# Column-tiled x-projection with a folding matmul, and the setup buffers that go with it

A Trainium2 kernel in raw Bass, reviewed for correctness before it was run.

## The reference

~~~python
import numpy as np
import jax
import jax.numpy as jnp
def _softmax(x, axis=-1):
    return jax.nn.softmax(x, axis=axis)
def _gelu(x):
    return jax.nn.gelu(x, approximate=True)
def _silu(x):
    return jax.nn.silu(x)
def _sigmoid(x):
    return jax.nn.sigmoid(x)
def _layernorm(x, axis=-1, eps=1e-05):
    m = jnp.mean(x, axis=axis, keepdims=True)
    v = jnp.var(x, axis=axis, keepdims=True)
    return (x - m) / jnp.sqrt(v + eps)
def _scatter_add(tgt, idx, src, axis=0):
    return tgt.at[idx].add(src)
def _segment_sum(src, seg, n):
    return jax.ops.segment_sum(src, seg, n)
kernel_name = 'mk_seq_preln_d1_jaxref_r4_0067f9'
def setup_inputs(seed: int=0):
    np.random.seed(seed)
    _w = jnp.asarray
    def _L0_attn_setup():
        import jax, jax.numpy as jnp
        import numpy as np
        D_MODEL = 256
        D_STATE = 16
        D_CONV = 4
        EXPAND = 2
        D_INNER = D_MODEL * EXPAND
        BATCH = 4
        SEQ_LEN = 1024
        def _silu(v):
            return v * jax.nn.sigmoid(v)
        key = jax.random.key(seed)
        ks = jax.random.split(key, 6)
        def rn(k, shape, scale):
            return jax.random.normal(k, shape, dtype=jnp.float32) * scale
        x = rn(ks[0], (BATCH, SEQ_LEN, D_MODEL), 1.0)
        in_proj_w = rn(ks[1], (2 * D_INNER, D_MODEL), D_MODEL ** (-0.5))
        conv_w = rn(ks[2], (D_INNER, 1, D_CONV), D_CONV ** (-0.5))
        conv_b = rn(ks[3], (D_INNER,), 0.02)
        x_proj_w = rn(ks[4], (2 * D_STATE + 1, D_INNER), D_INNER ** (-0.5))
        A_log = jnp.log(jnp.arange(1, D_STATE + 1, dtype=jnp.float32))
        D = jnp.ones((D_INNER,), jnp.float32)
        out_proj_w = rn(ks[5], (D_MODEL, D_INNER), D_INNER ** (-0.5))
        return dict(x=x, in_proj_w=in_proj_w, conv_w=conv_w, conv_b=conv_b, x_proj_w=x_proj_w, A_log=A_log, D=D, out_proj_w=out_proj_w)
    _L0_attn_in = _L0_attn_setup()
    def _L0_ffn_setup():
        import jax, jax.numpy as jnp
        import numpy as np
        D_MODEL = 256
        EXPANSION = 4
        D_HIDDEN = D_MODEL * EXPANSION
        NUM_STAGES = int(np.log2(D_HIDDEN))
        def butterfly(y, weights, dim):
            lead = y.shape[:-1]
            for stage in range(weights.shape[0]):
                s = 2 ** stage
                nb = dim // (2 * s)
                yr = y.reshape(*lead, nb, 2, s)
                a = yr[..., 0, :]
                b = yr[..., 1, :]
                w = weights[stage].reshape(nb, s, 2, 2)
                na = w[..., 0, 0] * a + w[..., 0, 1] * b
                nb2 = w[..., 1, 0] * a + w[..., 1, 1] * b
                y = jnp.stack([na, nb2], axis=-2).reshape(*lead, dim)
            return y
        key = jax.random.key(seed)
        ks = jax.random.split(key, 6)
        B, S = (4, 512)
        x = jax.random.normal(ks[0], (B, S, D_MODEL), jnp.float32)
        W_exp = jax.random.normal(ks[1], (D_MODEL, D_HIDDEN), jnp.float32) * 0.02
        b_exp = jnp.zeros((D_HIDDEN,), jnp.float32)
        up_weights = jax.random.normal(ks[2], (NUM_STAGES, D_HIDDEN // 2, 2, 2), jnp.float32) * 0.02
        up_bias = jnp.zeros((D_HIDDEN,), jnp.float32)
        down_weights = jax.random.normal(ks[3], (NUM_STAGES, D_HIDDEN // 2, 2, 2), jnp.float32) * 0.02
        W_con = jax.random.normal(ks[4], (D_HIDDEN, D_MODEL), jnp.float32) * 0.02
        b_con = jnp.zeros((D_MODEL,), jnp.float32)
        down_bias = jnp.zeros((D_MODEL,), jnp.float32)
        return dict(x=x, W_exp=W_exp, b_exp=b_exp, up_weights=up_weights, up_bias=up_bias, down_weights=down_weights, W_con=W_con, b_con=b_con, down_bias=down_bias)
    _L0_ffn_in = _L0_ffn_setup()
    _d = {'L0_attn_x': _L0_attn_in['x'], 'L0_attn_in_proj_w': _L0_attn_in['in_proj_w'], 'L0_attn_conv_w': _L0_attn_in['conv_w'], 'L0_attn_conv_b': _L0_attn_in['conv_b'], 'L0_attn_x_proj_w': _L0_attn_in['x_proj_w'], 'L0_attn_A_log': _L0_attn_in['A_log'], 'L0_attn_D': _L0_attn_in['D'], 'L0_attn_out_proj_w': _L0_attn_in['out_proj_w'], 'L0_ffn_W_exp': _L0_ffn_in['W_exp'], 'L0_ffn_b_exp': _L0_ffn_in['b_exp'], 'L0_ffn_up_weights': _L0_ffn_in['up_weights'], 'L0_ffn_up_bias': _L0_ffn_in['up_bias'], 'L0_ffn_down_weights': _L0_ffn_in['down_weights'], 'L0_ffn_W_con': _L0_ffn_in['W_con'], 'L0_ffn_b_con': _L0_ffn_in['b_con'], 'L0_ffn_down_bias': _L0_ffn_in['down_bias']}
    _x0 = _d['L0_attn_x']
    _d['L0_attn_x'] = jax.random.normal(jax.random.fold_in(jax.random.key(seed), 1), (2, 2048, 256), dtype=_x0.dtype)
    del _x0
    return _d
def reference(L0_attn_x, L0_attn_in_proj_w, L0_attn_conv_w, L0_attn_conv_b, L0_attn_x_proj_w, L0_attn_A_log, L0_attn_D, L0_attn_out_proj_w, L0_ffn_W_exp, L0_ffn_b_exp, L0_ffn_up_weights, L0_ffn_up_bias, L0_ffn_down_weights, L0_ffn_W_con, L0_ffn_b_con, L0_ffn_down_bias):
    def _L0_attn_ref(x, in_proj_w, conv_w, conv_b, x_proj_w, A_log, D, out_proj_w):
        import jax, jax.numpy as jnp
        import numpy as np
        D_MODEL = 256
        D_STATE = 16
        D_CONV = 4
        EXPAND = 2
        D_INNER = D_MODEL * EXPAND
        BATCH = 4
        SEQ_LEN = 1024
        def _silu(v):
            return v * jax.nn.sigmoid(v)
        b, l, _ = x.shape
        xz = jnp.einsum('bld,ed->ble', x, in_proj_w)
        x_inner, z = jnp.split(xz, 2, axis=-1)
        xc = jnp.transpose(x_inner, (0, 2, 1))
        xc = jax.lax.conv_general_dilated(xc, conv_w, window_strides=(1,), padding=[(D_CONV - 1, 0)], feature_group_count=D_INNER, dimension_numbers=('NCH', 'OIH', 'NCH'))
        xc = xc + conv_b[None, :, None]
        x_conv = _silu(jnp.transpose(xc, (0, 2, 1)))
        x_dbl = jnp.einsum('bld,ed->ble', x_conv, x_proj_w)
        delta = jax.nn.softplus(x_dbl[..., 0])
        B_ssm = x_dbl[..., 1:D_STATE + 1]
        C_ssm = x_dbl[..., D_STATE + 1:]
        A = -jnp.exp(A_log)
        def step(h, inp):
            x_t, d_t, B_t, C_t = inp
            dA = jnp.exp(d_t[:, None, None] * A)
            dB = d_t[:, None, None] * B_t[:, None, :]
            h = h * dA + x_t[:, :, None] * dB
            y_t = jnp.einsum('bdn,bn->bd', h, C_t)
            return (h, y_t)
        h0 = jnp.zeros((b, D_INNER, D_STATE), x.dtype)
        xs = (jnp.swapaxes(x_conv, 0, 1), jnp.swapaxes(delta, 0, 1), jnp.swapaxes(B_ssm, 0, 1), jnp.swapaxes(C_ssm, 0, 1))
        _, ys = jax.lax.scan(step, h0, xs)
        y = jnp.swapaxes(ys, 0, 1)
        y = y + x_conv * D
        y = y * _silu(z)
        return jnp.einsum('bld,od->blo', y, out_proj_w)
    def _L0_ffn_ref(x, W_exp, b_exp, up_weights, up_bias, down_weights, W_con, b_con, down_bias):
        import jax, jax.numpy as jnp
        import numpy as np
        D_MODEL = 256
        EXPANSION = 4
        D_HIDDEN = D_MODEL * EXPANSION
        NUM_STAGES = int(np.log2(D_HIDDEN))
        def butterfly(y, weights, dim):
            lead = y.shape[:-1]
            for stage in range(weights.shape[0]):
                s = 2 ** stage
                nb = dim // (2 * s)
                yr = y.reshape(*lead, nb, 2, s)
                a = yr[..., 0, :]
                b = yr[..., 1, :]
                w = weights[stage].reshape(nb, s, 2, 2)
                na = w[..., 0, 0] * a + w[..., 0, 1] * b
                nb2 = w[..., 1, 0] * a + w[..., 1, 1] * b
                y = jnp.stack([na, nb2], axis=-2).reshape(*lead, dim)
            return y
        h = jnp.einsum('bsd,dh->bsh', x, W_exp) + b_exp
        h = butterfly(h, up_weights, D_HIDDEN)
        h = jax.nn.gelu(h + up_bias, approximate=False)
        h = butterfly(h, down_weights, D_HIDDEN)
        y = jnp.einsum('bsh,hd->bsd', h, W_con) + b_con
        return y + down_bias
    x = L0_attn_x
    x = x + _L0_attn_ref(_layernorm(x, axis=-1), L0_attn_in_proj_w, L0_attn_conv_w, L0_attn_conv_b, L0_attn_x_proj_w, L0_attn_A_log, L0_attn_D, L0_attn_out_proj_w)
    x = x + _L0_ffn_ref(_layernorm(x, axis=-1), L0_ffn_W_exp, L0_ffn_b_exp, L0_ffn_up_weights, L0_ffn_up_bias, L0_ffn_down_weights, L0_ffn_W_con, L0_ffn_b_con, L0_ffn_down_bias)
    return x
_drawn_inputs = setup_inputs
def setup_inputs(seed=0):
    import zlib
    import numpy as np
    out = dict(_drawn_inputs(seed))
    spreads = {'L0_attn_D': (1.0, 0.2),
     'L0_ffn_b_exp': (0.0, 0.1),
     'L0_ffn_up_bias': (0.0, 0.1),
     'L0_ffn_b_con': (0.0, 0.1),
     'L0_ffn_down_bias': (0.0, 0.1)}
    factors = {'L0_attn_conv_b': 4.198}
    for name, (base, spread) in spreads.items():
        noise = np.random.default_rng([zlib.crc32(name.encode()), seed]).standard_normal(out[name].shape)
        drawn = base * np.exp(spread * noise) if base else spread * noise
        out[name] = jnp.asarray(drawn.astype(out[name].dtype))
    for name, factor in factors.items():
        out[name] = (out[name] * factor).astype(out[name].dtype)
    return out
~~~

## The kernel before

This version passed the check below.

Parts that the change does not touch are left out, as marked.

~~~python
from contextlib import ExitStack
import concourse.bass as bass
from concourse import mybir
F32 = mybir.dt.float32
F32R = mybir.dt.float32r
PARTS = ("high", "low")
PASSES = ((0, 0), (0, 1), (1, 0))
ALU = mybir.AluOpType
ACT = mybir.ActivationFunctionType
AXIS_X = mybir.AxisListType.X
P = 128
BATCH = 2
LENGTH = 2048
DM = 256
DI = 512
NS = 16
TAPS = 4
HID = 1024
TILE = 512
TILES = LENGTH // TILE
GR = TILE // P
MB = DM // P
CB = DI // P
HB = HID // P
BL = 16
NB = P // BL
HALO = TAPS - 1
XD = 1 + 2 * NS
SLOT = 32
HALF_TILE = TILE // 2
LOW = 7
HIGH = 3
EPS = 1e-5
ATANH = [1 / 11, 1 / 9, 1 / 7, 1 / 5, 1 / 3]
WIDE_ORDER = (
    [("in", e, 0) for e in range(8)] + [("xp", 0, 0)] + [("in", e, 1) for e in range(7)] + [("xp", 0, 1)]
    + [("y", n, 0) for n in range(CB)] + [("out", 0, 0), ("out", 1, 0), ("in", 7, 1)]
    + [("up", j, 0) for j in range(4)] + [("y", n, 1) for n in range(CB)]
    + [("up", 4, 0), ("out", 0, 1), ("out", 1, 1)] + [("up", j, 0) for j in range(5, HB)]
    + [("up", j, 1) for j in range(HB)]
)
SMALL_ORDER = (
    [("ln1T", m, b) for b in range(BATCH) for m in range(MB)]
# ... lines 44 to 50 left out
WIDE_BANKS = [2, 0, 1] * 5 + [2, 0] + [1, 2, 0, 1] + [2, 0, 1] + [2, 0, 1, 2] + [0, 1, 1, 2] + [0, 1, 2] * 4 + [0, 1]
TAKES = {"ln1T": 2, "ln2T": 2}
RING = 3
HRING = 2
FIRST_HALF_STEPS, VECTOR_STEPS = 47, 58
# ... lines 56 to 60 left out
class Banks:
    def __init__(self, nc, ctx, name, tiles, order, banks=None):
# ... lines 63 to 65 left out
        self.written = [ctx.enter_context(nc.semaphore(f"{name}{i}_written")) for i in range(len(tiles))]
        self.read = [ctx.enter_context(nc.semaphore(f"{name}{i}_read")) for i in range(len(tiles))]
# ... lines 68 to 84 left out
):
    ctx = ExitStack()
    with ctx:
        def sb(name, shape, dt=F32):
            return ctx.enter_context(nc.sbuf_tensor(name, shape, dt))
        def sem(name):
            return ctx.enter_context(nc.semaphore(name))
        with ExitStack() as under:
            low_w, paths, (wexpT, mixed) = (
                [under.enter_context(nc.sbuf_tensor(f"{name}{i}", shape, F32)) for i in range(2)]
                for name, shape in (("low_w", [P, 2 * HID]), ("paths", [P, HID]), ("mixed", [P, HB, DM + 1])))
        w_up = [sb(f"w_up_{part}", [P, MB, HID], F32R) for part in PARTS]
        hid = [sb(f"hid_{part}", [P, HRING, TILE], F32R) for part in PARTS]
        w_down = [sb(f"w_down_{part}", [P, HB, DM + 1], F32R) for part in PARTS]
        w_in = [sb(f"w_in_{part}", [P, MB, 2 * DI], F32R) for part in PARTS]
        w_x = sb("w_x", [P, CB, XD])
        w_out = sb("w_out", [P, CB, DM])
        bias_up = sb("bias_up", [P, HB])
        bias_out = sb("bias_out", [P, DM])
        taps = sb("taps", [P, CB, TAPS])
        tap_bias = sb("tap_bias", [P, CB])
        skip = sb("skip", [P, CB])
        rates = sb("rates", [P, NS])
        ident = sb("ident", [P, P])
        after = sb("after", [P, P])
        upto = sb("upto", [P, P])
        in_block = sb("in_block", [P, P])
        block_upto = sb("block_upto", [P, P])
# ... lines 113 to 118 left out
        rate_before = sb("rate_before", [P, NB, NS])
        x_in = [sb(f"x_in{b}", [P, GR, DM]) for b in range(BATCH)]
        xn1 = [sb(f"xn1_{b}", [P, GR, DM]) for b in range(BATCH)]
        xnT = [sb(f"xnT_{part}", [P, MB, TILE], F32R) for part in PARTS]
        xi = sb("xi", [P, CB, HALO + TILE])
        halo = [sb(f"halo{b}", [P, CB, HALO]) for b in range(BATCH)]
        xc = [sb(f"xc{b}", [P, CB, TILE]) for b in range(BATCH)]
        z = [sb(f"z{b}", [P, CB, TILE]) for b in range(BATCH)]
        x_tok = sb("x_tok", [P, GR, DI])
        state = [sb(f"state{b}", [P, DI]) for b in range(BATCH)]
        state_end = [sb(f"state_end{b}", [NS, DI]) for b in range(BATCH)]
        xdT = sb("xdT", [P, TILE])
        xd = sb("xd", [P, GR, XD])
        soft = sb("soft", [P, 10, GR])
        delta = sb("delta", [P, GR])
# ... lines 134 to 166 left out
        wide_banks = ctx.enter_context(nc.psum_tensor("wide", [P, RING, TILE], F32))
        wide = [wide_banks[:, i, :] for i in range(RING)]
        small = [ctx.enter_context(nc.psum_tensor(f"small{i}", [P, TILE], F32)) for i in range(RING)]
        acc = ctx.enter_context(nc.psum_tensor("acc", [P, GR, DM], F32))
        WIDE = Banks(nc, ctx, "wide", wide, WIDE_ORDER, WIDE_BANKS)
        SMALL = Banks(nc, ctx, "small", small, SMALL_ORDER)
        ACC = Banks(nc, ctx, "acc", [acc], [("down", 0, 0), ("down", 0, 1)])
# ... lines 174 to 237 left out
                eng.sem_inc(s.handle, s.total)
        in_loaded = [sem(f"in_loaded{h}") for h in range(2)]
        w_loaded = {name: sem(f"{name}_loaded") for name in ("x_proj", "out_proj", "exp", "con")}
        conv_loaded = sem("conv_loaded")
        s_loaded = sem("s_loaded")
        low_loaded = [sem(f"low_loaded{i}") for i in range(2)]
        CONV_LOADS, SMALL_LOADS = 4, 2 * HIGH + 4
        masks_made = sem("masks_made")
        mask_steps = sem("mask_steps")
        zeroed = sem("zeroed")
        perm_made = sem("perm_made")
        rates_exp = sem("rates_exp")
        made = sem("made")
        taken = [sem(f"taken{i}") for i in range(2)]
        highs = sem("highs")
        scaled = [sem(f"scaled{i}") for i in range(2)]
        mixed_up = [sem(f"mixed_up{i}") for i in range(2)]
        vector_setup = sem("vector_setup")
        W1 = DM + 1
        flat = "p a b -> p (a b)"
        raw_in = xc[0][:, :, :].rearrange(flat).rearrange("p (e d) -> p e d", d=DM)
        raw_exp = xc[1][:, :, :].rearrange(flat).rearrange("p (m h) -> p m h", h=HID)
        raw_out = sb("raw_out", [P, MB, DI])
        raw_x = b_hat[0:XD, :]
        perm = hid_f32[:, :, :].rearrange(flat)[:, 0:LOW * P].rearrange("p (s q) -> p s q", q=P)
        pathT = xn1[0][:, :, :].rearrange(flat).rearrange("p (g j) -> p g j", j=P)
        partial = x1[:, :, :].rearrange(flat)
        raw_con = low_w[1][:, :].rearrange("p (g d) -> p g d", d=DM)
        con_mixed = x1b_xn2[:, :, :, :].rearrange("p a b d -> p (a b) d")
        high_w = [sb(f"high_w{i}", [P, HIGH, HB // 2, 4]) for i in range(2)]
        bias_raw = sb("bias_raw", [P, 2, DM])
        up_bias_sb = sb("up_bias_sb", [P, HB])
        UP, DOWN = 0, 1
        low_at = [0]
        for s in range(LOW):
            low_at.append(low_at[-1] + HID // 2**s)
        steps = [
            [("w_in", m, 0) for m in range(MB)],
            [("w_in", m, 1) for m in range(MB)],
            [("w_x", 0, 0)],
            [("w_out", 0, 0), ("w_out", 1, 0)],
            [("wexpT", 0, 0), ("wexpT", 1, 0)],
            [("wexpT", 2, 0), ("wexpT", 3, 0)],
# ... lines 281 to 293 left out
        number = {product: n for n, product in enumerate(products)}
        acc_banks = [acc[:, 2 * i:2 * i + 2, :].rearrange(flat) for i in range(2)]
        def bank_for(product):
            return acc_banks[number[product] % 2]
# ... lines 298 to 303 left out
        def partial_paths(s):
            at = sum(HID // 2**r for r in range(s + 1, LOW))
            return partial[:, at:at + HID // 2**s]
        def mixing(i, stage):
            span, transposed = 2**stage, i == DOWN
# ... lines 309 to 318 left out
        MIXES = {UP: [(0, mixed, wexpT), (1, wexpT, mixed), (2, mixed, wexpT)],
# ... lines 320 to 331 left out
        def _(sp):
# ... lines 333 to 335 left out
            sp.dma_start(taps[:, :, :], conv_w.rearrange("(g p) o k -> p g (o k)", p=P)).then_inc(conv_loaded, 16)
            sp.dma_start(tap_bias[:, :], conv_b.rearrange("(g p) -> p g", p=P), allow_slow_non_contiguous=True).then_inc(conv_loaded, 16)
            sp.dma_start(skip[:, :], D.rearrange("(g p) -> p g", p=P), allow_slow_non_contiguous=True).then_inc(conv_loaded, 16)
            sp.dma_start(rates[:, :], A_log.partition_broadcast(P)).then_inc(conv_loaded, 16)
            load_first(1)
            sp.dma_start(raw_x, x_proj_w).then_inc(w_loaded["x_proj"], 16)
            load_low(sp, UP, up_weights)
            sp.dma_start(up_bias_sb[:, :], up_bias.rearrange("(g p) -> p g", p=P), allow_slow_non_contiguous=True).then_inc(s_loaded, 16)
            sp.dma_start(wexpT[:, :, DM], b_exp.rearrange("(g p) -> p g", p=P), allow_slow_non_contiguous=True).then_inc(s_loaded, 16)
            for n, row in enumerate((b_con, down_bias)):
                sp.dma_start(bias_raw[:, n, :], row.partition_broadcast(P)).then_inc(s_loaded, 16)
            for i, weights in enumerate((up_weights, down_weights)):
                for s in range(HIGH):
# ... lines 349 to 371 left out
        def _(pool):
            start(pool, by_pool)
            count = [0]
            def select(out_ap, in_ap, op, base, cm, pattern):
                pool.affine_select(out=out_ap, in_=in_ap, compare_op=op, fill=0.0, base=base, pattern=pattern,
                                   channel_multiplier=cm).then_inc(mask_steps, 1)
                count[0] += 1
                pool.wait_ge(mask_steps, count[0])
            pool.memset(ident[:, :], 0.0).then_inc(mask_steps, 1)
            pool.memset(minus_half[:, :], -0.5).then_inc(mask_steps, 1)
            count[0] = 2
            pool.wait_ge(mask_steps, count[0])
            pool.affine_select(out=ident[:, :], in_=ident[:, :], compare_op=ALU.not_equal, fill=1.0, base=0,
                               pattern=[[-1, P]], channel_multiplier=1).then_inc(masks_made, 1)
            pool.memset(halo[0][:, :, :], 0.0)
            pool.memset(halo[1][:, :, :], 0.0)
            pool.memset(xdT[:, :], 0.0).then_inc(zeroed, 1)
            def rstd_of(k, b, slot, var, ready):
                pool.wait_ge(var.handle, var.value(k, b, 1))
                pool.tensor_tensor(rstd[:, slot, :], var_eps[:, slot, :], minus_half[:, :], ALU.pow)\
                    .then_inc(ready.handle, 1)
            rstd_of(1, 0, 0, var1, rstd1)
            pool.wait_ge(masks_made, 1)
            for s in range(LOW):
                rows = 2**(s + 1)
                ins = pool.tensor_copy(perm[0:rows, s, :].rearrange("q (r w) -> q r w", w=rows),
                                       ident[0:rows, 0:rows].unsqueeze(1).to_broadcast([rows, P // rows, rows]))
            ins.then_inc(perm_made, 1)
            pool.memset(ones[:, :], 1.0).then_inc(mask_steps, 1)
# ... lines 401 to 416 left out
            for b in range(BATCH):
                pool.memset(state[b][:, :], 0.0)
                ins = pool.memset(state_end[b][:, :], 0.0)
            ins.then_inc(zeroed, 1)
            def place_c(k, b):
                read(pool, k, "xdtok", 0, b)
                written(pool, k, "cb", 1, b, ago=1)
                pool.tensor_tensor(c_place[:, :, :, :],
                                   xd[:, :, 1 + NS:XD].unsqueeze(3).to_broadcast([P, GR, NS, BL]),
                                   row_in_block[:, :].unsqueeze(1).unsqueeze(1).to_broadcast([P, GR, NS, BL]),
                                   ALU.mult).then_inc(c_placed.handle, 1)
# ... lines 428 to 459 left out
            def residual_with_bias(k, b):
                read(pool, k, "out", 1, b)
                pool.wait_ge(out_stored.handle, out_stored.value(k, b, 16, ago=1))
                pool.tensor_tensor(x1b, x1[:, :, :], bias_out[:, :].unsqueeze(1).to_broadcast([P, GR, DM]),
                                   ALU.add).then_inc(x1b_ready.handle, 1)
            def first_half(k):
                place_c(k, 0)
# ... lines 467 to 487 left out
            with pool.Fori(1, TILES) as k:
                second_half(k)
                first_half(k + 1)
            second_half(TILES, last=True)
        @block.tensor
        def _(pe):
            def make(product):
                name, i, h = product
                n = number[product]
                bank = bank_for(product)
                if n >= 2:
                    pe.wait_ge(taken[n % 2], n // 2)
                if name == "w_in":
                    pe.wait_ge(in_loaded[h], 16)
                    for q in range(4):
                        last = pe.transpose(bank[:, q * P:(q + 1) * P], raw_in[:, 4 * h + q, i * P:(i + 1) * P], ident[:, :])
                elif name == "w_x":
                    pe.wait_ge(w_loaded["x_proj"], 16)
                    for g in range(CB):
                        last = pe.transpose(bank[:, g * XD:(g + 1) * XD], raw_x[:, g * P:(g + 1) * P], ident[0:XD, 0:XD])
                elif name == "w_out":
                    pe.wait_ge(w_loaded["out_proj"], 16)
                    for q in range(2):
                        for o in range(MB):
                            at = (q * MB + o) * P
                            last = pe.transpose(bank[:, at:at + P], raw_out[:, o, (2 * i + q) * P:(2 * i + q + 1) * P], ident[:, :])
                elif name == "wexpT":
                    pe.wait_ge(w_loaded["exp"], 16)
                    for g in range(2):
                        for m in range(MB):
                            at = (g * MB + m) * P
                            last = pe.transpose(bank[:, at:at + P], raw_exp[:, m, (2 * i + g) * P:(2 * i + g + 1) * P], ident[:, :])
                elif name == "low":
                    pe.wait_ge(perm_made, 1)
                    pe.wait_ge(low_loaded[i], 16 * 2 * LOW)
                    for s, lo, hi, at in low_columns(i, h):
                        rows = 2**(s + 1)
                        last = pe.matmul(bank[:, at:at + hi - lo], perm[0:rows, s, :], low_w[i][0:rows, lo:hi],
                                         start=True, stop=True)
                elif name == "pathT":
                    for q in range(2):
                        wait_taken(pe, ("low", UP, q))
                    for q in range(4):
                        g = 4 * i + q
                        last = pe.transpose(bank[:, q * P:(q + 1) * P], paths[UP][:, g * P:(g + 1) * P], ident[:, :])
                elif name == "up_low":
                    if i == 0:
                        pe.wait_ge(s_loaded, 16 * SMALL_LOADS)
                        wait_taken(pe, ("pathT", 0, 0))
                        wait_taken(pe, ("pathT", 1, 0))
                    last = pe.matmul(bank[:, 0:W1], pathT[:, i, :], wexpT[:, i, :], start=True, stop=True)
                elif name == "w_up":
                    wait_mixed(pe, UP, HIGH - 1, HB - 1)
                    for q in range(4):
                        last = pe.transpose(bank[:, q * P:(q + 1) * P], wexpT[:, 4 * h + q, i * P:(i + 1) * P], ident[:, :])
                else:
                    for q in range(2):
                        wait_taken(pe, ("low", DOWN, q))
                    wait_mixed(pe, DOWN, HIGH - 1, HB - 1)
                    for g in range(2):
                        last = pe.matmul(bank[:, g * DM:(g + 1) * DM], paths[DOWN][:, (2 * i + g) * P:(2 * i + g + 1) * P],
                                         con_mixed[:, 2 * i + g, :], start=True, stop=True)
                last.then_inc(made, 1)
            def prepare(step):
                for product in steps[step]:
                    make(product)
                if step == 3:
                    for m in range(MB):
                        wait_taken(pe, ("w_in", m, 1))
                elif step == 4:
                    wait_taken(pe, ("w_x", 0, 0))
                elif step == 8:
                    pe.wait_ge(masks_made, 2)
                    pe.wait_ge(zeroed, 2)
                elif step == 14:
                    for h in range(2):
                        wait_taken(pe, ("w_out", h, 0))
                elif step == 16:
                    for q in range(4):
                        wait_taken(pe, ("w_down", q, 0))
            for banks in (WIDE, SMALL, ACC):
                for handle, total in zip(banks.written, banks.products):
                    pe.sem_inc(handle, total)
            start(pe, [down_steps])
            pe.wait_ge(masks_made, 1)
            def transposes(k, name, b, source, ready):
                for m in range(MB):
                    bank = tile_of(name, m, b)
                    free(pe, k, name, m, b)
                    for c in range(GR):
                        if m == 0:
                            pe.wait_ge(ready.handle, ready.value(k, b, c + 1))
                        last = pe.transpose(bank[:, c * P:(c + 1) * P], source[:, c, m * P:(m + 1) * P], ident[:, :])
                    mark_written(last, name, m, b)
            def in_projection(k, b, e):
                bank = tile_of("in", e, b)
                free(pe, k, "in", e, b)
                if e == 0:
                    for m in range(MB):
                        read(pe, k, "ln1T", m, b)
                for n, (m, w, x) in enumerate((m, w, x) for m in range(MB) for w, x in PASSES):
                    last = pe.matmul(bank[:, :], w_in[w][:, m, e * P:(e + 1) * P], xnT[x][:, m, :],
                                     start=n == 0, stop=n == MB * len(PASSES) - 1)
                mark_written(last, "in", e, b)
            def x_projection(k, b):
                bank = tile_of("xp", 0, b)
                free(pe, k, "xp", 0, b)
                for g in range(CB):
                    pe.wait_ge(xc_ready.handle, xc_ready.value(k, b, g + 1))
                    last = pe.matmul(bank[0:XD, :], w_x[:, g, :], xc[b][:, g, :], start=g == 0, stop=g == CB - 1)
                mark_written(last, "xp", 0, b)
            def tokens_first(k, b):
                for c in range(GR):
                    bank = tile_of("xtok", c, b)
                    free(pe, k, "xtok", c, b)
                    for g in range(CB):
                        last = pe.transpose(bank[:, g * P:(g + 1) * P], xc[b][:, g, c * P:(c + 1) * P], ident[:, :])
                    mark_written(last, "xtok", c, b)
            def xd_tokens_first(k, b):
                bank = tile_of("xdtok", 0, b)
                free(pe, k, "xdtok", 0, b)
                read(pe, k, "xp", 0, b)
                for c in range(GR):
                    last = pe.transpose(bank[:, c * P:(c + 1) * P], xdT[:, c * P:(c + 1) * P], ident[:, :])
                mark_written(last, "xdtok", 0, b)
            def step_sums(k, b):
                bank = tile_of("sums", 0, b)
                free(pe, k, "sums", 0, b)
                pe.wait_ge(delta_ready.handle, delta_ready.value(k, b, 1))
                for n, mask in enumerate((upto, block_upto, after)):
                    pe.matmul(bank[:, n * GR:(n + 1) * GR], mask[:, :], delta[:, :], start=True, stop=True)
                pe.matmul(bank[:, 12:13], dA[:, :, :].rearrange(flat), ones[:, 0:1], start=True, stop=True)
                mark_written(pe.matmul(bank[:, 16:16 + GR * BL], in_block[:, :], d_place[:, :, :].rearrange(flat),
                                       start=True, stop=True), "sums", 0, b)
            def gap_products(k, b):
                bank = tile_of("gap", 0, b)
                free(pe, k, "gap", 0, b)
                pe.wait_ge(gap_w_ready.handle, gap_w_ready.value(k, b, 1))
                for c in range(GR):
                    last = pe.matmul(bank[:, c * P:(c + 1) * P], gap_w[:, c, :, :].rearrange(flat), after[:, :],
                                     start=True, stop=True)
                mark_written(last, "gap", 0, b)
            def transpose_groups(k, name, b, source, ready):
# ... lines 631 to 633 left out
                for c in range(GR):
                    last = pe.transpose(bank[:, c * P:(c + 1) * P], source(c), ident[:, :])
                mark_written(last, name, 0, b)
            def state_inputs(k, b):
# ... lines 638 to 642 left out
                for c in range(GR):
                    last = pe.matmul(bank[SLOT * c:SLOT * c + NS, :], b_end[:, c, :], x_tok[:, c, :],
                                     start=True, stop=True)
                mark_written(last, "u", 0, b)
            def spread_c(k, b):
# ... lines 648 to 809 left out
            with pe.Fori(1, TILES) as k:
                second_half(k)
                first_half(k + 1)
            second_half(TILES, last=True)
        @block.scalar
        def _(act):
# ... lines 816 to 820 left out
            def receive(product):
                name, i, h = product
                bank = bank_for(product)
                act.wait_ge(made, number[product] + 1)
                if name in ("w_in", "w_up", "w_down"):
                    if name == "w_in":
                        target = w_in[0][:, i, h * 512:(h + 1) * 512]
                    elif name == "w_up":
                        target = w_up[0][:, i, h * 512:(h + 1) * 512]
                    else:
                        target = w_down[0][:, 2 * i:2 * i + 2, 0:DM]
                    act.activation(target, bank, ACT.Copy).then_inc(highs, 1)
                    return
                if name == "w_x":
                    ins = act.activation(w_x[:, :, :].rearrange(flat), bank[:, 0:CB * XD], ACT.Copy)
                elif name == "w_out":
                    ins = act.activation(w_out[:, 2 * i:2 * i + 2, :].rearrange(flat), bank, ACT.Copy)
                elif name == "wexpT":
                    ins = act.activation(wexpT[:, 2 * i:2 * i + 2, 0:DM], bank.rearrange("p (g m) -> p g m", m=DM), ACT.Copy)
                elif name == "pathT":
                    ins = act.activation(pathT[:, 4 * i:4 * i + 4, :].rearrange(flat), bank, ACT.Copy)
                else:
                    ins = act.activation(mixed[:, i, :], bank[:, 0:W1], ACT.Copy)
                ins.then_inc(taken[number[product] % 2], 1)
            def scale_blocks(i, n):
                if n == 0 and i == UP:
                    for g in range(HB - 2, HB):
# ... lines 848 to 852 left out
                for g, low, _, weight, _ in mixing(i, stage):
                    if n:
                        wait_mixed(act, i, n - 1, *needed_for_first_term(i, n, g, low))
                    act.activation(target[:, g, :], source[:, low, :], ACT.Copy, scale=weight).then_inc(scaled[i], 1)
            def prepare(step):
                for product in steps[step]:
                    if product[0] != "low":
                        receive(product)
            def take(k, name, i, b, out_ap, in_ap, last=True, **how):
                written(act, k, name, i, b)
                how.setdefault("func", ACT.Copy)
                ins = act.activation(out_ap, in_ap, how.pop("func"), **how)
                if last:
                    mark_read(ins, name, i, b)
                return ins
            def high_parts(k, name, b, last_use):
                written(act, k, *last_use)
                for m in range(MB):
                    take(k, name, m, b, xnT[0][:, m, :], tile_of(name, m, b)[:, :])
            def place_halo(k, b):
                act.wait_ge(convolved.handle, convolved.value(k, b, CB, ago=1))
                act.wait_ge(halo_saved.handle, halo_saved.value(k, b, 1, ago=1))
                act.activation(xi[:, :, 0:HALO], halo[b][:, :, :], ACT.Copy).then_inc(halo_moved.handle, 1)
                act.wait_ge(halo_moved.handle, halo_moved.value(k, b, 1))
            def save_halo(k, b):
                act.wait_ge(xi_copied.handle, xi_copied.value(k, b, CB))
                act.activation(halo[b][:, :, :], xi[:, :, TILE:TILE + HALO], ACT.Copy).then_inc(halo_saved.handle, 1)
            def first_tap(k, b, e):
                bank = tile_of("in", e, b)
                if e == 0:
                    act.wait_ge(gated.handle, gated.value(k, b, CB, ago=2))
                    written(act, k, "xtok", GR - 1, b, ago=2)
                take(k, "in", e, b, xi[:, e, HALO:], bank[:, :], last=False).then_inc(xi_copied.handle, 1)
                mark_read(act.activation(xc[b][:, e, :], bank[:, :], ACT.Identity, bias=tap_bias[:, e:e + 1],
                                         scale=taps[:, e, TAPS - 1:TAPS]), "in", e, b)
            def copy_z(k, b, e):
                take(k, "in", e, b, z[b][:, e - CB, :], tile_of("in", e, b)[:, :])
            def silu_x(k, b):
                for e in range(CB):
                    act.wait_ge(convolved.handle, convolved.value(k, b, e + 1))
                    act.activation(xc[b][:, e, :], xc[b][:, e, :], ACT.Silu).then_inc(xc_ready.handle, 1)
            def silu_z(k, b):
                read(act, k, "in", 7, b)
                act.activation(z[b][:, :, :], z[b][:, :, :], ACT.Silu).then_inc(z_ready.handle, 1)
            def take_xd(k, b):
                written(act, k, "xdtok", 0, b, ago=1)
                take(k, "xp", 0, b, xdT[0:XD, :], tile_of("xp", 0, b)[0:XD, :])
            def take_x_tok(k, b, c):
                if c == 0:
                    written(act, k, "y", CB - 1, b, ago=1)
                take(k, "xtok", c, b, x_tok[:, c, :], tile_of("xtok", c, b)[:, :])
            def load_exp_table():
                act.activation(exp_of_one[:, :], ones[:, 0:1], ACT.Exp)
            def exp_abs(k, b):
                act.wait_ge(abs_ready.handle, abs_ready.value(k, b, 1))
                act.activation(soft[:, 1, :], soft[:, 0, :], ACT.Exp, scale=-1.0).then_inc(exp_ready.handle, 1)
            def exp_sums(k, b):
                act.wait_ge(sums_ready.handle, sums_ready.value(k, b, 1))
                act.activation(decays[:, :, :, :].rearrange("p a c n -> p (a c n)"),
                               sums_A[:, :, :].rearrange(flat), ACT.Exp).then_inc(decays_ready.handle, 1)
                read(act, k, "u", 0, b, ago=1)
                act.activation(group_decay[:, :], group_sum[:, :], ACT.Exp).then_inc(group_decay_ready.handle, 1)
            def exp_gaps(k, b):
                written(act, k, "moff", 0, b, ago=1)
                take(k, "gap", 0, b, b_hat[:, :], tile_of("gap", 0, b)[:, :], func=ACT.Exp)
            def take_c_start(k, b):
                written(act, k, "y", CB - 1, b, ago=1)
                take(k, "ct", 0, b, c_startT[:, :], tile_of("ct", 0, b)[:, :])
            def take_c_block(k, b):
                written(act, k, "moff", 0, b, ago=1)
                take(k, "cbd", 0, b, c_hat[:, :], tile_of("cbd", 0, b)[:, :])
            def copy_first_state(k, b):
                read(act, k, "u", 0, b, ago=2)
                written(act, k, "y", CB - 1, b, ago=2)
                act.activation(state[b][0:NS, :], state_end[b][:, :], ACT.Copy).then_inc(first_state.handle, 1)
            def exp_diagonal(k, b):
                act.wait_ge(diag_gaps.handle, diag_gaps.value(k, b, 1))
                whole = diag[:, :, :, :].rearrange("p c n u -> p (c n u)")
                act.activation(whole, whole, ACT.Exp).then_inc(diag_exp.handle, 1)
            def gelu(k, b, j):
# ... lines 933 to 936 left out
                else:
                    act.wait_ge(down_steps.handle, down_steps.value(k, b, HB - 1, ago=1))
                take(k, "up", j, b, hid_f32[:, j % HRING, :], tile_of("up", j, b)[:, :], func=ACT.Gelu,
                     bias=bias_up[:, j:j + 1])
                read(act, k, "up", j, b)
                act.activation(hid[0][:, j % HRING, :], hid_f32[:, j % HRING, :], ACT.Copy).then_inc(hid_high.handle, 1)
            def first_half(k, beside=lambda step: None, scale=lambda i, n: None):
                place_halo(k, 0)
# ... lines 945 to 1024 left out
            act.activation(rates[:, :], rates[:, :], ACT.Exp).then_inc(rates_exp, 1)
            act.wait_ge(zeroed, 1)
            act.wait_ge(masks_made, 2)
            first_half(1, prepare, scale_blocks)
# ... lines 1029 to 1033 left out
        def _(dve):
# ... lines 1035 to 1043 left out
            def norm_stats(k, b, slot, source, var, link, groups=range(GR)):
# ... lines 1045 to 1048 left out
                link(ins)
                dve.tensor_scalar(var_eps[:, slot, :], mean_var[:, :, 1], EPS, None, ALU.add).then_inc(var.handle, 1)
            def normalise(k, b, slot, source, target, ready, normed):
                dve.wait_ge(ready.handle, ready.value(k, b, 1))
# ... lines 1053 to 1059 left out
            high_count = [0]
            def low_part(product, low, high):
                high_count[0] += 1
                dve.wait_ge(highs, high_count[0])
                dve.tensor_tensor(low, bank_for(product), high.bitcast(F32), ALU.subtract)\
                    .then_inc(taken[number[product] % 2], 1)
            def low_of_in(h):
                for m in range(MB):
                    low_part(("w_in", m, h), *(w_in[part][:, m, h * 512:(h + 1) * 512] for part in (1, 0)))
            def constants():
                dve.wait_ge(masks_made, 2)
                dve.wait_ge(rates_exp, 1)
                dve.tensor_reduce(row_in_block[:, :], ident[:, :].rearrange("p (j u) -> p u j", u=BL), AXIS_X, ALU.add)
                dve.tensor_tensor(m_mat[:, 0:P], block_upto[:, :], ident[:, :], ALU.subtract)
                link_setup(dve.tensor_scalar(rates[:, :], rates[:, :], -1.0, None, ALU.mult))
                dve.tensor_reduce(later_in_block[:, :], m_mat[:, 0:P].rearrange("p (j u) -> p u j", u=BL), AXIS_X, ALU.add)
                link_setup(dve.tensor_tensor(rate_before[:, :, :], before_block[:, :].unsqueeze(2).to_broadcast([P, NB, NS]),
                                       rates[:, :].unsqueeze(1).to_broadcast([P, NB, NS]), ALU.mult))
                dve.wait_ge(zeroed, 2)
            def multiply_paths(i):
                def extend(s, paths_to, low, bank, mark):
                    n = HID // 2**s if s else HID // 2
                    ins = dve.tensor_tensor(paths_to.rearrange("p (c i) -> p c i", i=2),
                                            bank.rearrange("p (c i) -> p c i", i=2),
                                            low.unsqueeze(2).to_broadcast([P, n // 2, 2]), ALU.mult)
# ... lines 1085 to 1090 left out
                dve.wait_ge(made, number[many] + 1)
                for s, lo, hi, at in reversed(low_columns(i, 3)):
                    bank = bank_for(many)[:, at:at + hi - lo]
                    if s == LOW - 1:
                        link_setup(dve.tensor_copy(partial_paths(s), bank))
# ... lines 1096 to 1103 left out
            def add_blocks(i, n):
                if (i, n) == (UP, 0):
                    dve.wait_ge(s_loaded, 16 * SMALL_LOADS)
                    dve.tensor_tensor(bias_out[:, :], bias_raw[:, 0, :], bias_raw[:, 1, :], ALU.add)
                stage, source, target = MIXES[i][n]
                for g, _, high, _, weight in mixing(i, stage):
# ... lines 1110 to 1112 left out
                    dve.scalar_tensor_tensor(target[:, g, :], source[:, high, :], weight, target[:, g, :],
                                             ALU.mult, ALU.add).then_inc(mixed_up[i], 1)
                if n == HIGH - 1:
                    wait_mixed(dve, i, n, HB - 1)
# ... lines 1117 to 1249 left out
            def gate(k, b, g):
# ... lines 1251 to 1265 left out
                else:
                    mark_read(ins, "y", 2 * pair, b)
                    read(dve, k, "y", 2 * pair, b)
                    dve.sem_inc(WIDE.read[WIDE.bank(("y", 2 * pair + 1, b))], 1)
                dve.tensor_tensor(yg[:, g, :], yg[:, g, :], z[b][:, g, :], ALU.mult).then_inc(gated.handle, 1)
            def first_residual(k, b, h):
                if h == 0:
# ... lines 1273 to 1298 left out
            def link(ins):
                at[1] += 1
                ins.then_inc(vector_steps.handle, 1)
                dve.wait_ge(vector_steps.handle, vector_steps.value(at[0], 0, at[1]))
            def first_half(k, add=lambda i, n: None, weights_in_parts=lambda *products: None, multiply=lambda i: None):
                at[:] = [k, 0]
                for e in range(CB):
# ... lines 1306 to 1398 left out
_INS = ["L0_attn_x", "L0_attn_in_proj_w", "L0_attn_conv_w", "L0_attn_conv_b", "L0_attn_x_proj_w", "L0_attn_A_log",
        "L0_attn_D", "L0_attn_out_proj_w", "L0_ffn_W_exp", "L0_ffn_b_exp", "L0_ffn_up_weights", "L0_ffn_up_bias",
        "L0_ffn_down_weights", "L0_ffn_W_con", "L0_ffn_b_con", "L0_ffn_down_bias"]
_OUT = ((BATCH, LENGTH, DM), "float32")
def kernel(**inputs):
# ... lines 1404 to 1409 left out
    for name in _INS:
        a = _np.ascontiguousarray(inputs[name])
        arrays[f"in_{name}_dram"] = a
        args.append(nc.dram_tensor(f"in_{name}_dram", a.shape, _mybir.dt.from_np(a.dtype), kind="ExternalInput").ap())
    shape, dtype = _OUT
    args.append(nc.dram_tensor("out_dram", shape, _mybir.dt.from_np(_np.dtype(dtype)), kind="ExternalOutput").ap())
# ... lines 1416 to 1419 left out
~~~

## The change

The x-projection has only 33 output columns, so it fills a small part of the PE array. The change pads `w_x` to 64 columns with zeros and sends even channel groups to PSUM partitions 0–63 and odd groups to 64–127, so that neighbouring matmuls use different column halves of the array. All 128 rows are copied to `xdT`. The former transpose to tokens becomes a matmul with a 0/1 matrix `fold`, which transposes and adds the two halves at once. `bias_raw` moves into `yg`, which is idle during setup, to pay for the extra SBUF.

~~~diff
--- before.py
+++ after.py
@@ -27,8 +27,9 @@
 HALO = TAPS - 1
 XD = 1 + 2 * NS
 SLOT = 32
 HALF_TILE = TILE // 2
+HALF = P // 2
 LOW = 7
 HIGH = 3
 EPS = 1e-5
 ATANH = [1 / 11, 1 / 9, 1 / 7, 1 / 5, 1 / 3]
@@ -96,9 +97,10 @@
         w_up = [sb(f"w_up_{part}", [P, MB, HID], F32R) for part in PARTS]
         hid = [sb(f"hid_{part}", [P, HRING, TILE], F32R) for part in PARTS]
         w_down = [sb(f"w_down_{part}", [P, HB, DM + 1], F32R) for part in PARTS]
         w_in = [sb(f"w_in_{part}", [P, MB, 2 * DI], F32R) for part in PARTS]
-        w_x = sb("w_x", [P, CB, XD])
+        w_x = sb("w_x", [P, CB, HALF])
+        fold = sb("fold", [P, XD])
         w_out = sb("w_out", [P, CB, DM])
         bias_up = sb("bias_up", [P, HB])
         bias_out = sb("bias_out", [P, DM])
         taps = sb("taps", [P, CB, TAPS])
@@ -246,8 +248,9 @@
         mask_steps = sem("mask_steps")
         zeroed = sem("zeroed")
         perm_made = sem("perm_made")
         rates_exp = sem("rates_exp")
+        folded = sem("folded")
         made = sem("made")
         taken = [sem(f"taken{i}") for i in range(2)]
         highs = sem("highs")
         scaled = [sem(f"scaled{i}") for i in range(2)]
@@ -264,9 +267,9 @@
         partial = x1[:, :, :].rearrange(flat)
         raw_con = low_w[1][:, :].rearrange("p (g d) -> p g d", d=DM)
         con_mixed = x1b_xn2[:, :, :, :].rearrange("p a b d -> p (a b) d")
         high_w = [sb(f"high_w{i}", [P, HIGH, HB // 2, 4]) for i in range(2)]
-        bias_raw = sb("bias_raw", [P, 2, DM])
+        bias_raw = yg[:, 0, :].rearrange("p (n d) -> p n d", d=DM)
         up_bias_sb = sb("up_bias_sb", [P, HB])
         UP, DOWN = 0, 1
         low_at = [0]
         for s in range(LOW):
@@ -384,9 +387,9 @@
             pool.affine_select(out=ident[:, :], in_=ident[:, :], compare_op=ALU.not_equal, fill=1.0, base=0,
                                pattern=[[-1, P]], channel_multiplier=1).then_inc(masks_made, 1)
             pool.memset(halo[0][:, :, :], 0.0)
             pool.memset(halo[1][:, :, :], 0.0)
-            pool.memset(xdT[:, :], 0.0).then_inc(zeroed, 1)
+            pool.memset(w_x[:, :, :], 0.0).then_inc(zeroed, 1)
             def rstd_of(k, b, slot, var, ready):
                 pool.wait_ge(var.handle, var.value(k, b, 1))
                 pool.tensor_tensor(rstd[:, slot, :], var_eps[:, slot, :], minus_half[:, :], ALU.pow)\
                     .then_inc(ready.handle, 1)
@@ -503,9 +506,9 @@
                         last = pe.transpose(bank[:, q * P:(q + 1) * P], raw_in[:, 4 * h + q, i * P:(i + 1) * P], ident[:, :])
                 elif name == "w_x":
                     pe.wait_ge(w_loaded["x_proj"], 16)
                     for g in range(CB):
-                        last = pe.transpose(bank[:, g * XD:(g + 1) * XD], raw_x[:, g * P:(g + 1) * P], ident[0:XD, 0:XD])
+                        last = pe.transpose(bank[:, g * HALF:g * HALF + XD], raw_x[:, g * P:(g + 1) * P], ident[0:XD, 0:XD])
                 elif name == "w_out":
                     pe.wait_ge(w_loaded["out_proj"], 16)
                     for q in range(2):
                         for o in range(MB):
@@ -555,8 +558,9 @@
                     for m in range(MB):
                         wait_taken(pe, ("w_in", m, 1))
                 elif step == 4:
                     wait_taken(pe, ("w_x", 0, 0))
+                    pe.wait_ge(folded, 1)
                 elif step == 8:
                     pe.wait_ge(masks_made, 2)
                     pe.wait_ge(zeroed, 2)
                 elif step == 14:
@@ -593,9 +597,11 @@
                 bank = tile_of("xp", 0, b)
                 free(pe, k, "xp", 0, b)
                 for g in range(CB):
                     pe.wait_ge(xc_ready.handle, xc_ready.value(k, b, g + 1))
-                    last = pe.matmul(bank[0:XD, :], w_x[:, g, :], xc[b][:, g, :], start=g == 0, stop=g == CB - 1)
+                    at = HALF * (g % 2)
+                    last = pe.matmul(bank[at:at + HALF, :], w_x[:, g, :], xc[b][:, g, :], start=g < 2, stop=g >= CB - 2,
+                                     skip_group_check=True)
                 mark_written(last, "xp", 0, b)
             def tokens_first(k, b):
                 for c in range(GR):
                     bank = tile_of("xtok", c, b)
@@ -607,9 +613,9 @@
                 bank = tile_of("xdtok", 0, b)
                 free(pe, k, "xdtok", 0, b)
                 read(pe, k, "xp", 0, b)
                 for c in range(GR):
-                    last = pe.transpose(bank[:, c * P:(c + 1) * P], xdT[:, c * P:(c + 1) * P], ident[:, :])
+                    last = pe.matmul(bank[:, c * P:c * P + XD], xdT[:, c * P:(c + 1) * P], fold[:, :], start=True, stop=True)
                 mark_written(last, "xdtok", 0, b)
             def step_sums(k, b):
                 bank = tile_of("sums", 0, b)
                 free(pe, k, "sums", 0, b)
@@ -831,9 +837,11 @@
                         target = w_down[0][:, 2 * i:2 * i + 2, 0:DM]
                     act.activation(target, bank, ACT.Copy).then_inc(highs, 1)
                     return
                 if name == "w_x":
-                    ins = act.activation(w_x[:, :, :].rearrange(flat), bank[:, 0:CB * XD], ACT.Copy)
+                    act.wait_ge(zeroed, 1)
+                    ins = act.activation(w_x[:, :, 0:XD], bank[:, 0:CB * HALF].rearrange("p (g w) -> p g w", w=HALF)[:, :, 0:XD],
+                                         ACT.Copy)
                 elif name == "w_out":
                     ins = act.activation(w_out[:, 2 * i:2 * i + 2, :].rearrange(flat), bank, ACT.Copy)
                 elif name == "wexpT":
                     ins = act.activation(wexpT[:, 2 * i:2 * i + 2, 0:DM], bank.rearrange("p (g m) -> p g m", m=DM), ACT.Copy)
@@ -895,9 +903,9 @@
                 read(act, k, "in", 7, b)
                 act.activation(z[b][:, :, :], z[b][:, :, :], ACT.Silu).then_inc(z_ready.handle, 1)
             def take_xd(k, b):
                 written(act, k, "xdtok", 0, b, ago=1)
-                take(k, "xp", 0, b, xdT[0:XD, :], tile_of("xp", 0, b)[0:XD, :])
+                take(k, "xp", 0, b, xdT[:, :], tile_of("xp", 0, b)[:, :])
             def take_x_tok(k, b, c):
                 if c == 0:
                     written(act, k, "y", CB - 1, b, ago=1)
                 take(k, "xtok", c, b, x_tok[:, c, :], tile_of("xtok", c, b)[:, :])
@@ -1068,8 +1076,9 @@
                     low_part(("w_in", m, h), *(w_in[part][:, m, h * 512:(h + 1) * 512] for part in (1, 0)))
             def constants():
                 dve.wait_ge(masks_made, 2)
                 dve.wait_ge(rates_exp, 1)
+                dve.tensor_tensor(fold[:, :], ident[:, 0:XD], ident[:, HALF:HALF + XD], ALU.add).then_inc(folded, 1)
                 dve.tensor_reduce(row_in_block[:, :], ident[:, :].rearrange("p (j u) -> p u j", u=BL), AXIS_X, ALU.add)
                 dve.tensor_tensor(m_mat[:, 0:P], block_upto[:, :], ident[:, :], ALU.subtract)
                 link_setup(dve.tensor_scalar(rates[:, :], rates[:, :], -1.0, None, ALU.mult))
                 dve.tensor_reduce(later_in_block[:, :], m_mat[:, 0:P].rearrange("p (j u) -> p u j", u=BL), AXIS_X, ALU.add)
~~~

## The check

The check is the build for the chip, then a run in the instruction-level simulator with its race detector on. The run must end, and the outputs must be finite and agree with the reference within bounds. The ways it can end:

A. it passes
B. a data race: two accesses to the same memory (SBUF, PSUM or DRAM) that nothing orders, a PSUM bank conflict among them
C. a semaphore race: a wait that different increments can meet, or an increment or clear that is not ordered with a wait and can change what the wait sees
D. deadlock or hang: instructions wait on each other for ever, whether the build finds the cycle, the simulator stops, or the run times out
E. NaN or inf turns up in an output or on the way
F. wrong values: finite, but they differ from the reference by more than the check allows
G. a read of memory that was never written or still holds another tile's data, or an access out of bounds
H. the build refuses the kernel: no space, an operand or instruction that the hardware rules do not allow, or a check of the builder such as low-precision accumulation
I. the chip stops the program with an error

## The review, before the run

**PSUM accumulation in `x_projection` (main risk).** Two groups are open at once in one wide bank.
- g=0 starts on partitions 0–63 and g=1 on 64–127. g=2 and g=3 then accumulate with `start=g < 2` false and `stop=g >= CB - 2` true.
- The Trainium skill's PSUM page says that a start clears the written bits only in the 32-partition quadrants it writes. Quadrants {0,1} and {2,3} are disjoint, so g=1 does not disturb g=0.
- A simulator that cleared the whole bank would lose g=0. `skip_group_check=True` silences the group check, so this rests on the bit rule.
- M=64 at base 0 or 64 is a legal column tile. `state_inputs` already writes fp32 tiles at `SLOT * c` with no explicit position.
- One increment on the last matmul suffices because matmuls complete in order, as `state_inputs` also assumes.

**Coverage of `xdT`.** Removing its memset is safe. Columns 33–63 of `w_x` are zero, so all 128 bank rows are written, and `take_xd` copies all of them. `fold` multiplies the padding rows by zero, and they hold finite zeros.

**Fold algebra.** `ident[:, 0:XD] + ident[:, HALF:HALF + XD]` is 1 where p=j or p=64+j. Then `xdT[:, tokens].T @ fold` gives row j plus row 64+j, in shape [128, 33]. Only 33 of each 128 bank columns are now written. The target `xd` is `[P, GR, XD]`, so its reader should need no others.

**`w_x` writers.**
- Pool memsets it and raises `zeroed`. ACT waits `zeroed` ≥ 1 before writing columns 0:XD. PE waits for that copy at step 4, so PE is ordered after the memset through ACT.
- `zeroed` still totals 2 (this memset and the state memsets), so the waits for 2 still hold.
- The transposes write `g*64 : g*64+33`, at most 225 of 512 columns. ACT's strided view reads exactly those.
- `w_x` is allocated outside the `under` overlay, whose two sides both come to 41024 bytes per partition.

**`folded`: hang risk.** PE waits for it at step 4, before `xp`.
- DVE raises it in `constants()`, after `masks_made` 2 and `rates_exp` 1.
- ACT raises `rates_exp` before `first_half(1, ...)`. Pool's masks need only DVE's early variance.
- A cycle would need `constants()` to follow something that PE makes after step 4. DVE's `first_half` takes only `add`, `weights_in_parts` and `multiply`, so `constants()` should run before it.
- `place_c` also reads `row_in_block` after waiting only on xdtok's read and an older PE product. In the version that passed, `constants()` must therefore precede that read.
- Earlier `low_of_in` work depends on PE steps 0 and 1 only.

**`bias_raw` in `yg[:, 0, :]` (least trust).**
- The 512 columns match `[2, 256]`. The DMA counts in `s_loaded` are unchanged at 10 loads, and DVE waits for all of them before the add.
- The danger is `gate(1, 0, 0)` overwriting the rows before `add_blocks(UP, 0)` reads them. Both run on DVE, so program order decides.
- `add_blocks(UP, 0)` is the first of six mixing stages. The down mix fills `con_mixed`, which lies in `x1b_xn2`. Pool writes `x1b` there in `residual_with_bias`, after waiting for "out" to be read.
- All six stages should therefore finish before the first residual, and the gates come before it. The first stage falling after a gate is implausible, though the exact call lines are not shown.
- Another early use of `yg` is possible only in hidden lines.

**Space.** `w_x` grows by 496 bytes and `fold` adds 132 per partition, while `bias_raw` frees 2048. One more semaphore is taken.

**Numerics.** The sum is only regrouped. The folding matmul multiplies fp32 values by 1 and 0.

**WAR on `xdT` and the banks.** `written(act, k, "xdtok", 0, b, ago=1)`, `read(pe, k, "xp", 0, b)` and `free` are unchanged and cover the wider footprint.

Chances: A 85%, B 4%, C 1%, D 3%, E 1%, F 3%, G 1%, H 2%, I 0%.

Forecast: A.

## The result

The version failed with a data race.

~~~text
RaceCondition: Single-core race (core 0)
WRITE(yg) without proper synchronization with prior op READ(yg) which is DVE instruction #120, but this WRITE is only synchronized with DVE instructions through #119.
Prior Instruction I-3354 : DVE TensorTensor wait:S[s_loaded]>=160 out=[dt.float32@bias_out_set:[[256, 128], [1, 256]]] in=[dt.float32@yg_set:[[2048, 128], [1, 256]], dt.float32@yg_set+256:[[2048, 128], [1, 256]]] op=AluOpType.add 
Current Instruction I-3391 : DVE TensorScalarPtr wait:S[wide2_written]>=22 out=[dt.float32@yg_set:[[2048, 128], [1, 512]]] in=[dt.float32@xc0_set:[[2048, 128], [1, 512]], dt.float32@skip_set:[[4, 128], [1, 1]], dt.float32@wide_set+512:[[1536, 128], [512, 2], [1, 256]]] op0=AluOpType.mult reverse0=False op1=AluOpType.add reverse1=False apply_transpose=False is_tensor_scalar_addr=False is_scalar_tensor_tensor=True is_tensor_tensor_scan=False negate_second_output=False  update:S[vector_steps]++1
~~~

## The repair

A later version passed the same check. Against the failing version:

~~~diff
--- before.py
+++ after.py
@@ -1107,19 +1107,19 @@
                 dve.wait_ge(made, number[one] + 1)
                 extend(1, partial_paths(1), partial_paths(2), bank_for(one), one)
                 for h in range(2):
                     half = ("low", i, h)
                     dve.wait_ge(made, number[half] + 1)
                     extend(0, paths[i][:, 512 * h:512 * (h + 1)], partial_paths(1)[:, 256 * h:256 * (h + 1)], bank_for(half), half)
             def add_blocks(i, n):
                 if (i, n) == (UP, 0):
                     dve.wait_ge(s_loaded, 16 * SMALL_LOADS)
-                    dve.tensor_tensor(bias_out[:, :], bias_raw[:, 0, :], bias_raw[:, 1, :], ALU.add)
+                    link_setup(dve.tensor_tensor(bias_out[:, :], bias_raw[:, 0, :], bias_raw[:, 1, :], ALU.add))
                 stage, source, target = MIXES[i][n]
                 for g, _, high, _, weight in mixing(i, stage):
                     dve.wait_ge(scaled[i], scaled_by(i, n, g))
                     if n:
                         wait_mixed(dve, i, n - 1, high)
                     dve.scalar_tensor_tensor(target[:, g, :], source[:, high, :], weight, target[:, g, :],
                                              ALU.mult, ALU.add).then_inc(mixed_up[i], 1)
                 if n == HIGH - 1:
                     wait_mixed(dve, i, n, HB - 1)
~~~

## Why

The fault comes from one line of the change and one old line that became unsafe because of it. The change made `bias_raw = yg[:, 0, :].rearrange("p (n d) -> p n d", d=DM)`, where before it had its own buffer. The old line, in `add_blocks(UP, 0)`, is `dve.tensor_tensor(bias_out[:, :], bias_raw[:, 0, :], bias_raw[:, 1, :], ALU.add)`. It carries no `then_inc`, and no wait that reaches the gate covers its end.

With its own buffer this did no harm to `bias_raw`, which no printed line wrote after the load. Now `gate` writes the same bytes later on the same engine.

The tool's two instructions fit these lines. I-3354 is the DVE add with inputs `yg` at 0 and at +256 and output `bias_out`. It waits for `s_loaded>=160`, which is 16 times `SMALL_LOADS` = 2 * 3 + 4 = 10. I-3391 writes 512 columns of `yg` from 0 and reads `xc0`, `skip` and two wide banks, so it is a gate for b=0.

Its wait, `wide2_written>=22`, gives the trip:
- `WIDE_BANKS` names bank 2 fifteen times per trip, and PE starts each counter at its own bank's total.
- Up to and including ("y", 1, 0), bank 2 is named seven times: five, then one, then one.
- 15 + 7 = 22, so this is the first trip. Banks 1 and 2 hold ("y", 0, 0) and ("y", 1, 0), which matches `wide_set+512` with a step of 512.

The add is DVE instruction #120. At the gate, the waits met so far prove completion only through #119. The add signals nothing, so in this code a wait on the completion of a later DVE instruction would have had to cover it. The mixing instructions that follow do raise `mixed_up`, but no chain of waits reaching this gate had included one of them. Program order alone does not satisfy the checker. It wants the read to have finished before the write.

The repair changes one statement: the add goes inside `link_setup(...)`. The body of `link_setup` is not printed. Its use in `constants()` and the printed sibling `link` (`then_inc`, then `dve.wait_ge` on the same count) indicate that DVE waits for the add to complete before it goes on. Every later DVE instruction, the gate included, is then ordered after the read.

On that reading this is a real ordering, not a silenced check; the version with it passed. Nothing else was altered. The padded `w_x`, the column-tiled accumulation with `skip_group_check=True`, `fold` and `folded` all passed as they were, so none of them made this check fail.

Not settled: which wait reaches #119, and exactly where the later mixing stages stand relative to this gate. That no `mixed_up` wait had covered #120 suggests that the second up stage's `wait_mixed(dve, i, n - 1, high)` comes after this gate.

## On a chip

No run shown tests this on a chip, and harm looks unlikely: the earlier instruction reads, the later one writes, the Trainium skill's TensorE page calls VectorE's queue strict FIFO, and in the code the first stage's mixing instructions stand between the two. The skill's VectorE page measures stale data between two instructions for a read after a write on the same engine without a semaphore; it gives no measurement for a write in one instruction after a read in an earlier one, so safety is not proved either.

## The review in hindsight

The review singled out the right pair, `add_blocks(UP, 0)` against `gate(1, 0, 0)` on `yg`, and called it the place of least trust. It then closed the suspicion with "Both run on DVE, so program order decides." That step was assumed and it is wrong under this check.

The printed code shows several places where DVE does not rely on its own order. `link` increments a semaphore and waits for it at once, `constants()` wraps some producers in `link_setup`, and `wait_mixed(dve, ...)` makes DVE wait for its own earlier mixing. The add had neither an increment nor a wait for its own end. Asking which semaphore proves that it has finished would have found none on its line.

The review then argued about whether the add comes before the gate in code order. It does, but that alone was not enough. Its claim was that all six mixing stages finish before the first residual, with the gates before it; if that was meant to place the stages before the gates too, it sits badly with the message: a `mixed_up` wait in the second stage would have proved completion beyond #119.

The rest of the analysis, on PSUM quadrants, `fold`, `zeroed` and `folded`, agreed with the later pass.

## What to carry to other kernels

When a buffer is folded into another to save space, list every last reader and writer under the old name and every first writer under the new one, and find the semaphore wait or explicit drain that separates each pair, even when both are on one engine such as DVE. A compute instruction without an increment has nothing on its own line that proves it finished, so look for a wait on the completion of a later compute instruction of its engine, or an explicit drain of that engine (an increment by the sequencer alone, or by a later DMA, with no such wait or drain before it, is no such proof), and check that it stands before the new writer. A missing wait that was harmless while a buffer was never rewritten can become a race once the buffer is shared.
